# A change to a kernel

A Trainium2 kernel in Tile. Each change is traced through the code before it is run; then its result is given, and at the end why.

## The inputs

From the reference program:

~~~python
kernel_name = 'mk_macaron_d4_jaxref_r8_82cc13'
~~~

The reference program's inputs, by name, type and shape:

~~~text
L0_attn_x: float32 [2, 512, 256]
L0_attn_q_w: float32 [256, 256]
L0_attn_k_w: float32 [256, 256]
L0_attn_v_w: float32 [256, 256]
L0_attn_g_w: float32 [256, 256]
L0_attn_out_w: float32 [256, 256]
L0_attn_fc1_w: float32 [256, 1024]
L0_attn_fc1_b: float32 [1024]
L0_attn_fc2_w: float32 [1024, 256]
L0_attn_fc2_b: float32 [256]
L0_attn_retn_norm_w: float32 [256]
L0_attn_final_norm_w: float32 [256]
L0_ffn_wg_router: float32 [32, 256]
L0_ffn_w_gate: float32 [32, 256, 176]
L0_ffn_w_up: float32 [32, 256, 176]
L0_ffn_w_down: float32 [32, 176, 256]
L0_ffn_ws_gate: float32 [256, 352]
L0_ffn_ws_up: float32 [256, 352]
L0_ffn_ws_down: float32 [352, 256]
L1_attn_Wq: float32 [256, 256]
L1_attn_bq: float32 [256]
L1_attn_Wk: float32 [256, 256]
L1_attn_bk: float32 [256]
L1_attn_Wv: float32 [256, 256]
L1_attn_bv: float32 [256]
L1_attn_Wo: float32 [256, 256]
L1_attn_bo: float32 [256]
L1_attn_Wi: float32 [256, 1]
L1_attn_bi: float32 [1]
L1_ffn_weight: float32 [256, 256]
L1_ffn_bias: float32 [256]
L2_attn_W_in: float32 [256, 1288]
L2_attn_conv_w: float32 [768, 4]
L2_attn_conv_b: float32 [768]
L2_attn_dt_bias: float32 [8]
L2_attn_A_log: float32 [8]
L2_attn_D_param: float32 [8]
L2_attn_norm_w: float32 [512]
L2_attn_W_out: float32 [512, 256]
L2_ffn_wg: float32 [256, 8]
L2_ffn_W: float32 [8, 256, 256]
L2_ffn_b: float32 [8, 256]
L3_attn_in_proj_w: float32 [256, 8512]
L3_attn_conv_w: float32 [4352, 4]
L3_attn_conv_b: float32 [4352]
L3_attn_dt_bias: float32 [64]
L3_attn_A_log: float32 [64]
L3_attn_D_param: float32 [64]
L3_attn_norm_w: float32 [4096]
L3_attn_out_proj_w: float32 [4096, 256]
L3_ffn_gate_w: float32 [8, 256]
L3_ffn_w1: float32 [8, 256, 176]
L3_ffn_w2: float32 [8, 176, 256]
L3_ffn_w3: float32 [8, 256, 176]
L3_ffn_sw1: float32 [256, 176]
L3_ffn_sw2: float32 [176, 256]
L3_ffn_sw3: float32 [256, 176]
~~~

## The kernel

This version passes the check below. Parts that the changes do not touch are left out, as marked.

~~~python
from contextlib import ExitStack, contextmanager, nullcontext
from functools import partial
from itertools import groupby
import numpy as np
import concourse.bass as bass
import concourse.tile as tile
from concourse import mybir
F32 = mybir.dt.float32
AF = mybir.ActivationFunctionType
ALU = mybir.AluOpType
AX = mybir.AxisListType
I32 = mybir.dt.int32
PSUM = bass.MemoryType.PSUM
DRAM = bass.MemoryType.DRAM
P = 128
B, S, D = 2, 512, 256
T = B * S
NC = T // P
CB = S // P
KD = D // P
EPS = 1e-5
NH, DH = 16, 16
WCOLS = 3072
_CST = {}
def _const_array():
    p = np.arange(P)[:, None]
    f = np.arange(P)[None, :]
    parts = {
# ... lines 29 to 38 left out
    at, out = 0, []
# ... lines 40 to 45 left out
def _retention_tables():
# ... lines 47 to 52 left out
    norm = np.sqrt(np.cumsum(np.exp(i * decay), 0))
# ... lines 54 to 56 left out
    for base in (cos, sin * sign):
        rows = [(base[:, None, :] * g[:, :, None]).reshape(S, D) for g in (qf, kf)]
# ... lines 59 to 62 left out
class Net:
    def __init__(self, ctx, tc, a, out):
# ... lines 65 to 67 left out
        self.dram = ctx.enter_context(tc.tile_pool(name="hbm", bufs=1, space=DRAM))
        self.turn, self.calls = 0, 0
# ... lines 70 to 89 left out
    def row(self, name, n=D, pool=None):
        t = (pool or self.keep).tile([P, n], F32, name="row_" + name)
        self.nc.gpsimd.dma_start(t, self.a[name].partition_broadcast(P))
        return t
# ... lines 94 to 97 left out
    def evac(self, out, in_):
        self.turn ^= 1
        if self.turn:
# ... lines 101 to 104 left out
    def in_order(self, tail, engines=("PE", "Activation", "DVE", "Pool")):
        traced = self.nc.cur_bb.bb.instructions
        last = traced[-1]
        yield
        start = next(k for k in reversed(range(len(traced))) if traced[k] is last) + 1
        for i in traced[start:]:
            e = i.engine.name
            if e in engines:
                if e in tail:
                    self.tc.add_manual_dep(
                        i,
                        tail[e].name,
                        mybir.DependencyInfo(mybir.DependencyClass.NoSync, mybir.DependencyReason.DATA),
                        reason="in_order",
                    )
                tail[e] = i
    def rsqrt(self, out, in_, scale=1.0):
        self.nc.scalar.activation(out, in_, AF.Sqrt, bias=self.eps, scale=scale)
        self.nc.vector.reciprocal(out, out)
    def settle(self, b):
        if b in self.pending:
            self.pending.pop(b)()
# ... lines 127 to 130 left out
    def transpose_tokens(self, src, dst, psum, half):
        for k in range(KD):
            ps = psum.tile([P, S], F32, tag="mm", name="ps_tr")
            for j in range(CB):
                self.nc.tensor.transpose(
                    ps[:, j * P : (j + 1) * P], src[:, j, k * P : (k + 1) * P], self.ident
                )
            self.evac(dst[:, k, half * S : (half + 1) * S], ps)
    def moments(self, pool, b):
        nc = self.nc
        self.settle(b)
        st = pool.tile([P, CB, 6], F32, name=f"ln_st{b}")
        mv = pool.tile([P, CB, 2], F32, name=f"ln_mv{b}")
        for cc in range(CB):
# ... lines 145 to 147 left out
    def layernorm(self, pool, xn, b):
        nc = self.nc
        mv = self.moments(pool, b)
        rstd = pool.tile([P, CB], F32, name=f"ln_rstd{b}")
        nc.gpsimd.tensor_scalar(rstd, mv[:, :, 1], EPS, None, ALU.add)
        nc.gpsimd.tensor_tensor(rstd, rstd, self.mhalf, ALU.pow)
        for cc in range(CB):
            c = b * CB + cc
            nc.vector.tensor_scalar(
                xn[:, cc, :], self.x[:, c, :], mv[:, cc, 0:1], rstd[:, cc : cc + 1], ALU.subtract, ALU.mult
            )
# ... lines 159 to 169 stand in the diff
        nc.scalar.activation(out, h, AF.Square)
        nc.vector.tensor_reduce(r, out, AX.X, ALU.add)
        self.rsqrt(r, r, scale=1.0 / D)
        for c in range(NC):
            nc.vector.scalar_tensor_tensor(out[:, c, :], h[:, c, :], r[:, c : c + 1], w, ALU.mult, ALU.mult)
# ... lines 175 to 194 left out
    def logits(self, pool, psum, xT, wT, e):
        lg = pool.tile([P, NC, e], F32, name="lg")
        ps = psum.tile([P, NC, e], F32, tag="mm", name="ps_lg")
        for c in range(NC):
            for k in range(KD):
                self.nc.tensor.matmul(
                    ps[:, c, :], xT[:, k, c * P : (c + 1) * P], wT[:, k, :], start=(k == 0), stop=(k == KD - 1)
# ... lines 202 to 204 left out
    def router_weights(self, pool, psum, hbm, e):
        nc = self.nc
        w = pool.tile([e, D], F32, name="router")
        nc.sync.dma_start(w, hbm)
        wT = pool.tile([P, KD, e], F32, name="routerT")
        ps = psum.tile([P, KD, e], F32, tag="mm", name="ps_rt")
        for k in range(KD):
# ... lines 212 to 230 stand in the diff
        acc = [psA.tile([P, 2, D], F32, tag="acc", name=f"acc{i}") for i in range(2)]
        def front(gv, uv, bw):
            pg = psM.tile([P, S], F32, tag="mm", name="pg")
            pu = psM.tile([P, S], F32, tag="mm", name="pu")
            for ps, wv in ((pg, gv), (pu, uv)):
                for k in range(KD):
                    nc.tensor.matmul(ps[:bw], wv[:, k, :], xT[:, k, cols], start=(k == 0), stop=(k == KD - 1))
            s = work.tile([P, S], F32, tag="s", name="s")
            h = work.tile([P, S], F32, tag="h", name="h")
            nc.scalar.activation(s[:bw], pg[:bw], AF.Silu)
            nc.vector.scalar_tensor_tensor(h[:bw], s[:bw], scale, pu[:bw], ALU.mult, ALU.mult)
            return h
        def back(h, dv, bw, first, last):
            for tc_ in range(CB):
                nc.tensor.matmul(
                    acc[tc_ // 2][:, tc_ % 2, :],
                    h[:bw, tc_ * P : (tc_ + 1) * P],
                    dv,
# ... lines 249 to 253 left out
        for n, (gv, uv, dv, bw) in enumerate(blocks):
            h = front(gv, uv, bw)
            if pending is not None:
                back(*pending)
            pending = (h, dv, bw, n == 0, n == len(blocks) - 1)
        back(*pending)
        for i in range(2):
            c0 = half * CB + 2 * i
            nc.vector.tensor_tensor(self.x[:, c0 : c0 + 2, :], self.x[:, c0 : c0 + 2, :], acc[i], ALU.add)
    def comb_transposed(self, pool, psum, comb, groups):
        ct = pool.tile([8, groups, T], F32, name="combT")
        for g in range(groups):
            for half in range(B):
                ps = psum.tile([8, S], F32, tag="mm", name="ps_ct")
# ... lines 268 to 271 left out
                self.evac(ct[:, g, half * S : (half + 1) * S], ps)
        return ct
    def slot_lists(self, sb, tp, psM, mask, e, n, cap, r):
        nc = self.nc
        LO, CT = 32, 32
        HI = n // LO
        ET = CT // HI
        NG = e // (ET * P // CT)
# ... lines 280 to 283 left out
        pos = psM.tile([P, NC + 1, e], F32, tag="mm", name="ps_pos")
# ... lines 285 to 288 left out
        row = tp.tile([P, NC, e], F32, name="sl_row")
        for c in range(NC):
            nc.vector.tensor_tensor_scan(row[:, c, :], self.ones[:, :e], mask[:, c, :], 0.0, ALU.mult, ALU.add)
        nc.vector.tensor_tensor(row, row, first.unsqueeze(2).to_broadcast([P, NC, e]), ALU.add)
        full = sb.tile([P, 1], F32, name="sl_full")
        nc.vector.tensor_reduce(full, pos[:, NC, :], AX.X, ALU.max)
# ... lines 295 to 322 left out
        ps = psM.tile([P, NG, LO, ET], F32, tag="mm", name="ps_sl")
# ... lines 324 to 343 left out
        pt = psM.tile([P, NG, P // 4], F32, tag="mm", name="ps_slt")
# ... lines 345 to 351 left out
        get = sb.tile([P, nt], I32, name="sl_get")
# ... lines 353 to 358 left out
    def experts_sparse(self, ew, ps, xes, table, rows, lists, w, ex, f, tiles, per, ahead=4, wp=None):
        nc = self.nc
        get, put = lists
        FH = f // 2
        g, up, down = w
# ... lines 364 to 438 left out
        st, held = {}, {}
# ... lines 440 to 460 left out
    def moe(self, pre, names, E, F, K, FS, PER, tiles, cap, r, scores, scale):
# ... lines 462 to 465 left out
        with ExitStack() as es:
            lists = es.enter_context(tc.tile_pool(name="f0li", bufs=1))
            table = self.dram.tile([T, RW], F32, name=f"table{self.calls}")
            rows = self.dram.tile([r * T, D], F32, name=f"rows{self.calls}")
# ... lines 470 to 473 left out
            with ExitStack() as fs:
                psA = fs.enter_context(tc.tile_pool(name="f0a", bufs=2, space=PSUM))
                psM = fs.enter_context(tc.tile_pool(name="f0m", bufs=4, space=PSUM))
                psL = fs.enter_context(tc.tile_pool(name="f0l", bufs=2, space=PSUM))
                xT = fs.enter_context(tc.tile_pool(name="xT", bufs=1)).tile([P, KD, T], F32, name="xT")
                work = fs.enter_context(tc.tile_pool(name="f0w", bufs=2))
                sb = fs.enter_context(tc.tile_pool(name="f0", bufs=1))
                with tc.tile_pool(name="ln", bufs=1) as lp:
                    tv = table[:, :D].rearrange("(b c p) d -> b p c d", p=P, b=B)
                    rT = self.router_weights(sb, psM, router, E)
                    tail = {}
                    with self.in_order(tail, ("PE",)):
                        for b in range(B):
                            xn = lp.tile([P, CB, D], F32, name=f"xn{b}")
# ... lines 488 to 499 left out
                get, put, full = self.slot_lists(lists, sb, psL, mask, E, PER * P, cap, r)
# ... lines 501 to 514 left out
            with tc.tile_pool(name="f0p", bufs=1, space=PSUM) as psE:
# ... lines 516 to 519 left out
            with tc.tile_pool(name="f0q", bufs=1, space=PSUM) as psE:
                some = nc.values_load(over[0:1, 0:1], min_val=0, max_val=1)
                wp = es.enter_context(tc.tile_pool(name="f0o", bufs=3))
                with tc.If(some > 0):
                    rest = list(range(len(tiles), -(-cap // P)))
                    self.experts_sparse(ew, psE, xes, *args, rest, PER, ahead=0, wp=wp)
        def add_rows(b):
            for c0 in range(b * CB, (b + 1) * CB, 2):
# ... lines 528 to 530 left out
                for i in range(2):
                    y, xc, n = y2[:, i], self.x[:, c0 + i, :], K
# ... lines 533 to 539 left out
    def l0_ffn(self):
        nc = self.nc
        E, K = 32, 6
# ... lines 543 to 562 left out
    def l0_weights(self):
        with self.tc.tile_pool(name="l0keep", bufs=1) as sb:
# ... lines 565 to 575 left out
    def l0_attn(self):
        nc, tc, a = self.nc, self.tc, self.a
        pre = "L0_attn_"
        HQ = 32
        NQ = P // HQ
        NG = NH // NQ
        assert NQ == NG
        with ExitStack() as es:
            sb = es.enter_context(tc.tile_pool(name="a0", bufs=1))
            wk = es.enter_context(tc.tile_pool(name="a0w", bufs=2))
            psS = es.enter_context(tc.tile_pool(name="a0s", bufs=1, space=PSUM))
            psM = es.enter_context(tc.tile_pool(name="a0m", bufs=3, space=PSUM))
# ... lines 588 to 598 left out
            def scales(b):
                bs = slice(b * CB, (b + 1) * CB)
# ... lines 601 to 608 left out
            for i in range(2):
                ts.append(sb.tile([P, 2, NH, HQ], F32, name=f"t{i}"))
                nc.gpsimd.memset(ts[i], 0.0)
            for i in range(4):
                vas.append(sb.tile([P, NH, HQ], F32, name=f"va{i}"))
                nc.gpsimd.memset(vas[i], 0.0)
                nc.gpsimd.memset(vas[i][:, :, DH : DH + 1], 1.0)
            for i in range(3):
                kvs.append(sb.tile([P, NG, P], F32, name=f"kv{i}"))
                nc.gpsimd.memset(kvs[i], 0.0)
            S_ = [dict() for _ in range(NC)]
            def norm(c):
                hn = wk.tile([P, D], F32, tag="hn", name="hn")
                nc.vector.tensor_scalar(
                    hn, self.x[:, c, :], mvs[c // CB][:, c % CB, 0:1], rr[:, c : c + 1], ALU.subtract, ALU.mult
                )
                nc.scalar.activation(
                    h0[:, c, :], self.x[:, c, :], AF.Identity, bias=nb[:, c : c + 1], scale=rstd[:, c : c + 1]
                )
                pt = psM.tile([P, KD, P], F32, tag="mm", name="pt_h")
                for k in range(KD):
                    nc.tensor.transpose(pt[:, k, :], hn[:, k * P : (k + 1) * P], self.ident)
                hT = wk.tile([P, KD, P], F32, tag="hT", name="hT")
                for k in range(KD):
                    nc.scalar.mul(hT[:, k, :], pt[:, k, :], nw[:, k : k + 1])
                S_[c]["hT"] = hT
            def project(c):
                cc, hT = c % CB, S_[c].pop("hT")
                pq = psM.tile([P, 2 * D], F32, tag="mm", name="pq")
                for k in range(KD):
                    nc.tensor.matmul(pq, hT[:, k, :], w1[:, k, 0:2, :], start=(k == 0), stop=(k == KD - 1))
                pv = psM.tile([P, 2, D], F32, tag="mm", name="pv")
# ... lines 641 to 664 left out
            def turn(c):
                cc, t, va = c % CB, S_[c].pop("t"), S_[c]["va"]
                for n, name in ((1, "kT"), (0, "qT")):
                    pt = psM.tile([P, NG, P], F32, tag="mm", name="pt_" + name)
                    for g in range(NG):
                        nc.tensor.transpose(
                            pt[:, g, :], t[:, n, g * NQ : (g + 1) * NQ, :].rearrange("p h d -> p (h d)"), self.ident
                        )
                    S_[c][name] = wk.tile([P, NG, P], F32, tag=name, name=name)
                    nc.scalar.copy(S_[c][name], pt)
                if cc < CB - 1:
                    kv, old = kvs[c % 3], kvs[(c - 1) % 3]
                    pk = psM.tile([P, NG, P], F32, tag="mm", name="pkv")
                    for g in range(NG):
                        nc.tensor.matmul(
                            pk[:, g, :],
                            t[:, 1, g * NQ : (g + 1) * NQ, :].rearrange("p h d -> p (h d)"),
                            va[:, g * NQ : (g + 1) * NQ, :],
                            start=True,
                            stop=True,
                        )
                    for r in range(NQ):
                        q = slice(r * HQ, (r + 1) * HQ)
                        if cc == 0:
                            nc.vector.tensor_copy(kv[q, :, q], pk[q, :, q])
                        else:
                            nc.vector.tensor_tensor(kv[q, :, q], pk[q, :, q], old[q, :, q], ALU.add)
# ... lines 692 to 735 left out
                pt = psM.tile([P, NG, P], F32, tag="mm", name="pt_o")
# ... lines 737 to 760 left out
                pt = psM.tile([P, KD, P], F32, tag="mm", name="pt_d")
# ... lines 762 to 766 left out
            def out(c):
                odT = S_[c].pop("odT")
                pw = psM.tile([P, D], F32, tag="mm", name="pw")
                for k in range(KD):
                    nc.tensor.matmul(pw, odT[:, k, :], w1[:, k, 4, :], start=(k == 0), stop=(k == KD - 1))
                xc, hc = self.x[:, c, :], h0[:, c, :]
# ... lines 773 to 778 left out
            def mlp_in(b):
                bs = slice(b * CB, (b + 1) * CB)
# ... lines 781 to 788 left out
                    pt = psM.tile([P, CB, P], F32, tag="mm", name="pt_m")
# ... lines 790 to 792 left out
            def mlp_up(b, fs):
                if b not in gTs:
                    gTs[b] = wk.tile([P, NF, S], F32, tag="gT", name="gT", bufs=1)
                for f in fs:
                    pf = psS.tile([P, S], F32, tag=f"s{f % 4}", name="pf")
                    for k in range(KD):
                        nc.tensor.matmul(
                            pf, w2[:, k, f * P : (f + 1) * P], mT[b][:, k, :], start=(k == 0), stop=(k == KD - 1)
                        )
                    nc.scalar.activation(gTs[b][:, f, :], pf, AF.Gelu_apprx_tanh, bias=fb1[:, f : f + 1])
# ... lines 803 to 805 left out
                    py = psS.tile([P, D], F32, tag=f"s{cc % 4}", name="py")
# ... lines 807 to 812 left out
            norm(0)
# ... lines 814 to 818 left out
            for s in range(NC + 4):
                if 0 <= s - 2 < NC:
                    scores(s - 2)
                if s + 1 < NC:
                    norm(s + 1)
# ... lines 824 to 834 left out
                if 0 <= s - 1 < NC:
                    turn(s - 1)
# ... lines 837 to 844 left out
    def l1_ffn_ahead(self):
        nc, tc = self.nc, self.tc
        self.bwT = self.keep.tile([P, KD, D], F32, name="bwT")
        self.hb = self.row("L1_ffn_bias")
        with tc.tile_pool(name="f1p", bufs=1) as sb, tc.tile_pool(name="f1pm", bufs=2, space=PSUM) as psM:
# ... lines 850 to 854 left out
            bw = sb.tile([P, KD, D], F32, name="bw")
            nc.vector.tensor_scalar(bw, w, 0.0, 2.0, ALU.is_ge, ALU.mult)
            for c in range(KD):
                nc.vector.tensor_scalar(bw[:, c, :], bw[:, c, :], -1.0, al[:, c : c + 1], ALU.add, ALU.mult)
            nc.vector.tensor_tensor(bw, bw, w, ALU.subtract)
            nc.vector.tensor_tensor(bw, bw, w, ALU.add)
            for k in range(KD):
                ps = psM.tile([P, D], F32, tag="mm", name="ps_bw")
                for c in range(KD):
                    nc.tensor.transpose(ps[:, c * P : (c + 1) * P], bw[:, c, k * P : (k + 1) * P], self.ident)
                nc.vector.tensor_scalar(self.bwT[:, k, :], ps, 0.5, None, ALU.mult)
            nc.vector.tensor_scalar(self.hb, self.hb, 0.5, None, ALU.mult)
    def l1_ffn(self):
# ... lines 868 to 874 stand in the diff
                nc.vector.tensor_tensor(xb, xb, self.hb.unsqueeze(1).to_broadcast([P, CB, D]), ALU.add)
                for c in range(b * CB, (b + 1) * CB):
                    ps = psM.tile([P, D], F32, tag="mm", name="ps_y")
                    for k in range(KD):
                        nc.tensor.matmul(
                            ps, xT[:, k, c * P : (c + 1) * P], self.bwT[:, k, :], start=(k == 0), stop=(k == KD - 1)
                        )
                    nc.vector.tensor_tensor(self.x[:, c, :], self.x[:, c, :], ps, ALU.add)
    def l1_attn(self):
# ... lines 884 to 889 left out
        with ExitStack() as es:
            psS = es.enter_context(tc.tile_pool(name="a1s", bufs=1, space=PSUM))
            psM = es.enter_context(tc.tile_pool(name="a1m", bufs=2, space=PSUM))
            sb = es.enter_context(tc.tile_pool(name="a1", bufs=1))
            wt = self.w("w4")[:, : KD * 4 * D].rearrange("p (k n d) -> p k n d", k=KD, n=4)
            for n, name in enumerate(("Wq", "Wk", "Wv", "Wo")):
# ... lines 896 to 899 left out
            bv, bo, bi = self.row(pre + "bv"), self.row(pre + "bo"), self.row(pre + "bi", 1)
            before = sb.tile([P, CB, S], F32, name="before")
# ... lines 902 to 905 left out
            xn = sb.tile([P, NC, D], F32, name="xn")
            xT = sb.tile([P, KD, T], F32, name="xT")
            for b in range(B):
                xr = xn[:, b * CB : (b + 1) * CB, :]
                self.layernorm(sb, xr, b)
                self.transpose_tokens(xr, xT, psM, b)
                xb = self.x[:, b * CB : (b + 1) * CB, :]
                nc.vector.tensor_tensor(xb, xb, bo.unsqueeze(1).to_broadcast([P, CB, D]), ALU.add)
            pi = psM.tile([P, NC], F32, tag="mm", name="pi")
            for c in range(NC):
                for k in range(KD):
                    nc.tensor.matmul(
                        pi[:, c : c + 1],
                        xT[:, k, c * P : (c + 1) * P],
# ... lines 920 to 931 left out
            for b in range(B):
                bs = slice(b * CB, (b + 1) * CB)
                pb = psM.tile([P, S], F32, tag="mm", name="pb")
# ... lines 935 to 964 left out
                    pq = psM.tile([P, S], F32, tag="mm", name="pq")
# ... lines 966 to 978 left out
                px = psM.tile([P, KD + 1, P], F32, tag="mm", name="px")
# ... lines 980 to 999 left out
                pk = psM.tile([P, KD, P], F32, tag="mm", name="pk")
# ... lines 1001 to 1020 left out
                pv = psM.tile([P, D], F32, tag="mm", name="pv")
# ... lines 1022 to 1032 left out
            NQ = NH // Q
# ... lines 1034 to 1050 left out
            def turn(n):
                p = st[n]
                pt = psS.tile([P, Q, P], F32, name=f"ps_t{n % 2}")
                for h in range(Q):
                    nc.tensor.transpose(pt[:, h, :], p[:, h, :], self.ident)
                pT = sb.tile([P, Q, P], F32, name=f"pT{n % 2}")
                nc.scalar.copy(pT, pt)
                st[n] = pT
            def values(n):
# ... lines 1060 to 1062 left out
                pT = st.pop(n)
# ... lines 1064 to 1067 left out
                if q == NQ - 1:
                    finish(c, po.pop(c))
            def finish(c, pc):
                em = sb.tile([P, NH], F32, tag="em", name="em", bufs=2)
                nc.scalar.activation(em, mx[:, c, :], AF.Exp, scale=-1.0)
# ... lines 1073 to 1079 left out
            def project(c):
                of = outs.pop(c)
                pt = psM.tile([P, KD, P], F32, tag="mm", name="pt2")
# ... lines 1083 to 1086 left out
                pw = psM.tile([P, D], F32, tag="mm", name="pw")
# ... lines 1088 to 1092 left out
            for n in range(N + 5):
# ... lines 1094 to 1097 left out
                if 0 <= n - 2 < N:
                    turn(n - 2)
# ... lines 1100 to 1102 left out
    def l2_weights(self):
        nc, tc, a = self.nc, self.tc, self.a
        E = 8
        pre = "L2_ffn_"
        self.mixer_constants("L2_attn_", 8)
        with tc.tile_pool(name="f2keep", bufs=1) as keep:
# ... lines 1109 to 1113 left out
            with tc.tile_pool(name="f2pm", bufs=4, space=PSUM) as psM:
# ... lines 1115 to 1120 left out
                            ps = psM.tile([P, 2, KD, P], F32, tag="mm", name="ps_w8")
# ... lines 1122 to 1128 left out
                                ps.rearrange("p e c d -> p (e c d)"),
                            )
            yield
    def l2_ffn(self):
        nc, tc = self.nc, self.tc
# ... lines 1134 to 1140 stand in the diff
            lg = self.logits(sb, psM, xT, self.wg8, E)
            m = sb.tile([P, NC], F32, name="m")
            oh = sb.tile([P, NC, E], F32, name="oh")
            bc = m.unsqueeze(2).to_broadcast([P, NC, E])
            nc.vector.tensor_reduce(m, lg, AX.X, ALU.max)
            nc.vector.tensor_tensor(oh, lg, bc, ALU.is_equal)
            nc.vector.tensor_tensor(lg, lg, bc, ALU.subtract)
            nc.scalar.activation(lg, lg, AF.Exp)
# ... lines 1149 to 1156 left out
            for c in range(NC):
                cs = slice(c * P, (c + 1) * P)
                xc = self.x[:, c, :]
                pb = psM.tile([P, D], F32, tag="mm", name="pb")
                nc.tensor.matmul(pb, combT[:, 0, cs], self.b8, start=True, stop=True)
                nc.vector.tensor_tensor(xc, xc, pb, ALU.add)
                for e2 in range(E // 2):
                    ps = psM.tile([P, 2, D], F32, tag="mm", name="ps_y")
                    for k in range(KD):
                        nc.tensor.matmul(
                            ps, xT[:, k, cs], self.w8T[:, k, 2 * e2 : 2 * e2 + 2, :], start=(k == 0), stop=(k == KD - 1)
                        )
                    for e in range(2):
                        ei = 2 * e2 + e
                        nc.vector.scalar_tensor_tensor(
                            xc, ps[:, e, :], lg[:, c, ei : ei + 1], xc, ALU.mult, ALU.add
                        )
    def mixer_constants(self, pre, nh):
        nc, tc, a = self.nc, self.tc, self.a
        NX = nh * 64 // P
        R = NX + 2
        prm = self.keep.tile([P, 2, nh], F32, name=pre + "prm")
        for n, name in enumerate(("dt_bias", "A_log")):
            nc.sync.dma_start(prm[:, n, :], a[pre + name].partition_broadcast(P))
        cols = self.keep.tile([P, 7, R], F32, name=pre + "cols")
        with tc.tile_pool(name=pre + "c", bufs=1) as sb, tc.tile_pool(name=pre + "cp", bufs=1, space=PSUM) as ps:
            cw = sb.tile([R, P, 4], F32, name="cwr")
            nc.sync.dma_start(cw, a[pre + "conv_w"].rearrange("(m p) w -> m p w", p=P))
            v = sb.tile([R, 3, P], F32, name="vr")
            nc.vector.memset(v, 0.0)
            nc.sync.dma_start(v[:, 0, :], a[pre + "conv_b"].rearrange("(m p) -> m p", p=P))
            nc.sync.dma_start(v[:NX, 1, :], a[pre + "norm_w"].rearrange("(m p) -> m p", p=P))
            d = sb.tile([NX, 2], F32, name="dr")
            nc.sync.dma_start(d, a[pre + "D_param"].rearrange("(m two) -> m two", two=2))
            nc.vector.tensor_copy(
                v[:NX, 2, :].rearrange("m (two d) -> m two d", two=2), d.unsqueeze(2).to_broadcast([NX, 2, P // 2])
            )
            pt = ps.tile([P, 7, R], F32, name="pt_c")
            for w in range(4):
                nc.tensor.transpose(pt[:, w, :], cw[:, :, w], self.ident[:R, :R])
# ... lines 1197 to 1200 left out
    wb = None
    def mamba_ahead(self, pre, win, nh):
        NB = 2 * P + nh
        self.wb = self.w("wb")[:, : KD * NB].rearrange("p (k f) -> p k f", k=KD)
        self.nc.sync.dma_start(self.wb, self.a[pre + win][:, 2 * nh * 64 :].rearrange("(k p) f -> p k f", p=P))
    def mamba(self, pre, win, wout, nh):
        nc, tc, a = self.nc, self.tc, self.a
        HP, HG = 64, 8
        DI = nh * HP
        NG = nh // HG
        GC = HG * HP
# ... lines 1212 to 1221 stand in the diff
            if self.wb is None:
                self.mamba_ahead(pre, wname, nh)
            wb, self.wb = self.wb, None
            cw, cb, nw, dcol, prm = self.mix
            cw = cw.rearrange("p w m -> p m w")
            top = psA.tile([P, P], F32, name="top")
            nc.vector.memset(top, TOP)
            M = psA.tile([P, CB, P], F32, name="M")
            dt = sb.tile([P, NC, nh], F32, name="dt")
            dA = sb.tile([P, NC, nh], F32, name="dA")
            dec = sb.tile([P, NC, nh], F32, name="dec")
# ... lines 1233 to 1239 stand in the diff
                d, da = dt[:, bs, :], dA[:, bs, :]
                sh = [P, CB, nh]
                t1 = wk.tile(sh, F32, tag="dt1", name="dt1", bufs=1)
                t2 = wk.tile(sh, F32, tag="dt2", name="dt2", bufs=1)
                pd = psM.tile(sh, F32, tag="mm", name="pd")
                for cc in range(CB):
                    c = b * CB + cc
                    for k in range(KD):
                        nc.tensor.matmul(
                            pd[:, cc, :], xT[:, k, c * P : (c + 1) * P], wb[:, k, 2 * P :], start=(k == 0), stop=(k == KD - 1)
                        )
                nc.vector.tensor_tensor(t1, pd, prm[:, 0, :].unsqueeze(1).to_broadcast(sh), ALU.add)
                nc.vector.scalar_tensor_tensor(t2, t1, -1.0, t1, ALU.mult, ALU.min)
                if b == 0:
# ... lines 1254 to 1261 stand in the diff
                nc.vector.scalar_tensor_tensor(
                    da, d, -1.0, nA.unsqueeze(1).to_broadcast(sh), ALU.mult, ALU.mult
                )
                nc.vector.tensor_scalar(t1, d, 1e-18, None, ALU.max)
                nc.scalar.activation(jb[:, bs, :], t1, AF.Ln)
                cr = wk.tile([nh, 2, S], F32, tag="cr", name="cr", bufs=1)
                ps = psM.tile([nh, S], F32, tag="mm", name="ps_row")
                for cc in range(CB):
                    nc.tensor.matmul(
                        ps[:, cc * P : (cc + 1) * P],
                        dA[:, b * CB + cc, :],
                        self.c["le"][:, :P],
# ... lines 1274 to 1290 stand in the diff
                    nc.scalar.activation(out[:, bs, :], ps, AF.Exp)
                nc.vector.tensor_tensor(dec[:, bs, :], dec[:, bs, :], d, ALU.mult)
            def conv(wv, m, b, out):
                pp = psM.tile([P, S], F32, tag="mm", name="pp")
                for k in range(KD):
# ... lines 1296 to 1316 stand in the diff
                for cc in range(CB):
                    cs = slice(b * S + cc * P, b * S + (cc + 1) * P)
                    bt = BTs[b][:, cc * P : (cc + 1) * P]
                    nc.tensor.transpose(pb[:, cc, :], bt, self.ident)
                    nc.tensor.matmul(pm[:, cc, :], bt, CT[:, cs], start=True, stop=True)
                nc.scalar.copy(Bt[:, b * CB : (b + 1) * CB, :], pb)
                m = wk.tile([P, CB, P], F32, tag="xd", name="Msb")
                nc.vector.tensor_tensor(
                    m, pm, self.c["le"][:, :P].unsqueeze(1).to_broadcast([P, CB, P]), ALU.mult
                )
                nc.scalar.copy(M, m)
            def bp(t):
                return t.unsqueeze(2).to_broadcast([P, HG, HP])
            wxs = {}
            def fetch_wx(b, g):
                wxs[b, g] = wk.tile([P, KD, GC], F32, tag="wx", name="wx")
                nc.sync.dma_start(
                    wxs[b, g], win[:, DI + g * GC : DI + (g + 1) * GC].rearrange("(k p) f -> p k f", p=P)
                )
            def new_unit(b, g):
# ... lines 1337 to 1339 left out
                u["wx"] = wxs.pop((b, g))
                u["wo"] = wt[:, KD * GC : KD * GC + NM * D].rearrange("p (c d) -> p c d", d=D)
                gc = slice(g * GC, (g + 1) * GC)
                nc.sync.dma_start(u["wz"], win[:, gc].rearrange("(k p) f -> p k f", p=P))
                nc.sync.dma_start(u["wo"], wout[gc, :].rearrange("(c p) d -> p c d", p=P))
                u["xt"] = self.w("xt")[:, : CB * GC].rearrange("p (c f) -> p c f", c=CB)
                u["xc"] = wk.tile([P, NM, S], F32, tag="xc", name="xc")
                u["state"] = wk.tile([P, HG, HP], F32, tag="state", name="state")
# ... lines 1348 to 1358 stand in the diff
                    nc.tensor.transpose(pt[:, cc, :], u["xc"][:, m, cc * P : (cc + 1) * P], self.ident)
                nc.scalar.copy(u["xt"][:, :, m * P : (m + 1) * P], pt)
                n = u["g"] * NM + m
                nc.scalar.mul(u["xc"][:, m, :], u["xc"][:, m, :], dcol[:, n : n + 1])
            def fetch(u, cc):
                c = u["b"] * CB + cc
                k = {"u": u, "cc": cc, "c": c, "hs": slice(u["g"] * HG, (u["g"] + 1) * HG)}
                if cc % 2 == 0:
# ... lines 1367 to 1377 stand in the diff
                for h in range(HG):
                    n = k["u"]["g"] * HG + h
                    nc.vector.scalar_tensor_tensor(
                        k["lm"][:, h, :], k["lm"][:, h, :], jb[:, k["c"], n : n + 1], top, ALU.add, ALU.min
                    )
            def raised(k):
                nc.scalar.activation(k["lm2"], k["lm2"], AF.Exp)
            def masked(k):
                nc.vector.tensor_tensor(
                    k["lm"], k["lm"], M[:, k["cc"], :].unsqueeze(1).to_broadcast([P, HG, P]), ALU.mult
                )
            def from_start(k):
                if k["cc"] > 0:
                    ct = CT[:, k["c"] * P : (k["c"] + 1) * P].unsqueeze(1).to_broadcast([P, HG, P])
                    nc.gpsimd.tensor_tensor(k["ce"], k["ce"], ct, ALU.mult)
            def z_gate(k):
                u, c = k["u"], k["c"]
                pz = psM.tile([P, NM, P], F32, tag="mm", name="pz")
                for m in range(NM):
                    for kk in range(KD):
                        nc.tensor.matmul(
                            pz[:, m, :],
                            u["wz"][:, kk, m * P : (m + 1) * P],
                            xT[:, kk, c * P : (c + 1) * P],
# ... lines 1402 to 1404 left out
                k["sg"] = wk.tile([P, NM, P], F32, tag="sg", name="sg")
                nc.scalar.activation(k["sg"], pz, AF.Silu)
            def to_end(k):
                u, c = k["u"], k["c"]
                if k["cc"] < CB - 1:
                    k["xd"] = wk.tile([P, HG, HP], F32, tag="xd", name="xd")
                    x3 = u["xt"][:, k["cc"], :].rearrange("p (h d) -> p h d", h=HG)
                    nc.gpsimd.tensor_tensor(k["xd"], x3, bp(dec[:, c, k["hs"]]), ALU.mult)
            def main(k):
                u, cc, c, state = k["u"], k["cc"], k["c"], k["u"]["state"]
                py = k["py"] = psA.tile([P, NM, P], F32, name="py")
                for m in range(NM):
                    srcs = [(u["xt"][:, cc, :], k["lm"])]
                    if cc > 0:
                        srcs.append((state.rearrange("p h d -> p (h d)"), k["ce"]))
                    for n, (w, v) in enumerate(srcs):
# ... lines 1421 to 1432 left out
            def new_state(k):
                cc, c, state = k["cc"], k["c"], k["u"]["state"]
                if cc < CB - 1:
                    pst = psM.tile([P, HG, HP], F32, tag="mm", name="pst")
# ... lines 1437 to 1442 left out
            def gate(k):
                u, cc, py = k["u"], k["cc"], k["py"]
                y = k["y"] = wk.tile([P, NM, P], F32, tag="y", name="y")
                nc.vector.tensor_tensor(y, u["xc"][:, :, cc * P : (cc + 1) * P], py, ALU.add)
                nc.gpsimd.tensor_tensor(y, y, k["sg"], ALU.mult)
            def squares(k):
# ... lines 1449 to 1452 left out
                else:
                    sq = wk.tile([P, GC], F32, tag="sq", name="sq")
# ... lines 1455 to 1457 left out
            def project(k):
                u, cc = k["u"], k["cc"]
                for m in range(NM):
                    nc.tensor.matmul(
# ... lines 1462 to 1465 left out
                        stop=(u["g"] == NG - 1 and m == NM - 1),
                        skip_group_check=True,
                    )
            def add_row(b):
                pr = psM.tile([P, CB], F32, tag="mm", name="pr")
                for cc in range(CB):
                    for m in range(NM):
                        nc.tensor.matmul(
# ... lines 1474 to 1477 left out
                            stop=(m == NM - 1),
                        )
                rs = wk.tile([P, CB], F32, tag="rs", name="rs")
                self.rsqrt(rs, pr, scale=1.0 / DI)
                for cc in range(CB):
                    xc = self.x[:, b * CB + cc, :]
                    nc.vector.scalar_tensor_tensor(
                        xc, yacc[cc // 2][:, cc % 2, :], rs[:, cc : cc + 1], xc, ALU.mult, ALU.add
                    )
            assert NM == CB
            us = {}
            order = [(b, g) for b in range(B) for g in range(NG)]
            steps = [(n, cc) for n in range(len(order)) for cc in range(CB)]
            NS = len(steps)
            def unit(n):
                if n not in us:
                    us[n] = new_unit(*order[n])
                return us[n]
            ks, lms = {}, {}
# ... lines 1497 to 1523 stand in the diff
                last = order[n] == (0, NG - 1)
                k, ahead = ks[s], s + 2 < NS
                with self.in_order(tail):
                    if s > 0:
                        squares(ks[s - 1])
                    if cc == 0 and n + 2 < len(order):
                        fetch_wx(*order[n + 2])
                    chunk(s + 3)
                    if cc % 2 and ahead:
# ... lines 1533 to 1539 stand in the diff
                    z_gate(k)
                    to_end(k)
                    if rest:
                        rest()
                        back = (us[n + 1], cc)
                    if cc % 2 and ahead:
                        raised(ks[s + 1])
                    elif cc % 2 == 0:
                        masked(ks[s + 1])
                    if s + 1 < NS:
                        from_start(ks[s + 1])
                    main(k)
                    gate(k)
                    if cc % 2 == 0 and ahead:
                        exponents(ks[s + 2])
                    if s > 0:
                        project(ks.pop(s - 1))
                if s > 0 and n and cc == 0 and order[n][1] == 0:
                    add_row(order[n - 1][0])
# ... lines 1559 to 1569 stand in the diff
    def l2_attn(self):
        self.mamba("L2_attn_", "W_in", "W_out", 8)
    def l3_attn_ahead(self):
        self.mamba_ahead("L3_attn_", "in_proj_w", 64)
    def l3_attn(self):
        self.mamba("L3_attn_", "in_proj_w", "out_proj_w", 64)
    def store(self):
        for b in range(B):
            self.settle(b)
# ... lines 1579 to 1586 left out
def macaron_kernel(tc, a, out, stages=STAGES):
    with ExitStack() as ctx:
        net = Net(ctx, tc, a, out)
        at = 0
# ... lines 1591 to 1593 left out
        for layer, parts in groupby(stages, lambda s: s[:2]):
            with getattr(net, layer + "_weights", nullcontext)():
                for s in parts:
                    at += 1
                    net.ahead = getattr(net, stages[at] + "_ahead", None) if at < len(stages) else None
# ... lines 1599 to 1618 left out
~~~

## The check

Each version is built for the chip and then run in the instruction-level simulator with its race detector on. The run must end, and the outputs must be finite and agree with the reference within bounds. A version can fail by a data race, a semaphore race, a deadlock, NaN or inf, wrong values, a read of memory that it has not written, or a refusal by the build. The simulator fills memory that was never written with NaN and refuses most reads of bytes that still belong to an earlier tile. Tile gives a tile its slot at its first write; tiles of one tag take their slots in the order in which the code first writes them, while other ready work may be reordered; a deadlock over slots is found when the kernel is built.

## Change 1, to the kernel above

~~~diff
--- before.py
+++ after.py
@@ -159,11 +159,16 @@
     def layernorm_T(self, es, psum):
         xT = es.enter_context(self.tc.tile_pool(name="xT", bufs=1)).tile([P, KD, T], F32, name="xT")
         p = es.enter_context(self.tc.tile_pool(name="ln", bufs=1))
+        xns = {}
+        def norm(b):
+            xns[b] = p.tile([P, CB, D], F32, tag="xn", name="xn")
+            self.layernorm(p, xns[b], b)
+        def turn(b):
+            self.transpose_tokens(xns.pop(b), xT, psum, b)
         def row(b):
-            xn = p.tile([P, CB, D], F32, tag="xn", name="xn")
-            self.layernorm(p, xn, b)
-            self.transpose_tokens(xn, xT, psum, b)
-        return xT, row
+            norm(b)
+            turn(b)
+        return xT, row, norm, turn
     def rms(self, pool, out, h, w):
         nc = self.nc
         r = pool.tile([P, NC], F32, tag="rms", name="rms")
@@ -212,19 +217,22 @@
             nc.tensor.transpose(ps[:, k, :], w[:, k * P : (k + 1) * P], self.ident[:e, :e])
         nc.vector.tensor_copy(wT, ps)
         return wT
-    def load_shared(self, g, up, down, f, bw=88):
+    def load_shared(self, g, up, down, f):
         nc = self.nc
+        n = -(-f // P)
+        bw = P if n > 2 else f // n
         w = self.w("wsh")
         gv = w[:, : KD * f].rearrange("p (k f) -> p k f", k=KD)
         uv = w[:, KD * f : 2 * KD * f].rearrange("p (k f) -> p k f", k=KD)
-        dv = w[:bw, 2 * KD * f : 2 * KD * f + f // bw * D].rearrange("p (c d) -> p c d", d=D)
+        dv = w[:, 2 * KD * f : 2 * KD * f + n * D].rearrange("p (c d) -> p c d", d=D)
         nc.sync.dma_start(gv, g.rearrange("(k p) f -> p k f", p=P))
         nc.sync.dma_start(uv, up.rearrange("(k p) f -> p k f", p=P))
-        nc.sync.dma_start(dv, down.rearrange("(c p) d -> p c d", p=bw))
-        return [
-            (gv[:, :, i * bw : (i + 1) * bw], uv[:, :, i * bw : (i + 1) * bw], dv[:, i, :], bw)
-            for i in range(f // bw)
-        ]
+        full = f // bw
+        nc.sync.dma_start(dv[:bw, :full], down[: full * bw].rearrange("(c p) d -> p c d", p=bw))
+        if full < n:
+            nc.sync.dma_start(dv[: f - full * bw, full], down[full * bw :])
+        at = [(i * bw, min((i + 1) * bw, f)) for i in range(n)]
+        return [(gv[:, :, a:b], uv[:, :, a:b], dv[: b - a, i, :], b - a) for i, (a, b) in enumerate(at)]
     def shared_unit(self, work, psA, psM, xT, blocks, half, scale):
         nc = self.nc
         cols = slice(half * S, (half + 1) * S)
@@ -868,7 +876,7 @@
         nc, tc = self.nc, self.tc
         with ExitStack() as es:
             psM = es.enter_context(tc.tile_pool(name="f1m", bufs=8, space=PSUM))
-            xT, row = self.layernorm_T(es, psM)
+            xT, row, norm, turn = self.layernorm_T(es, psM)
             for b in range(B):
                 row(b)
                 xb = self.x[:, b * CB : (b + 1) * CB, :]
@@ -1134,7 +1142,7 @@
         E = 8
         with ExitStack() as es:
             psM = es.enter_context(tc.tile_pool(name="f2m", bufs=8, space=PSUM))
-            xT, row = self.layernorm_T(es, psM)
+            xT, row, norm, turn = self.layernorm_T(es, psM)
             for b in range(B):
                 row(b)
             sb = es.enter_context(tc.tile_pool(name="f2", bufs=1))
@@ -1212,10 +1220,11 @@
         NM = GC // P
         NX = DI // P
         TOP = 85.0
+        few = NG == 1
         wname, win, wout = win, a[pre + win], a[pre + wout]
         with ExitStack() as es:
             psM = es.enter_context(tc.tile_pool(name=pre + "m", bufs=3, space=PSUM))
-            xT, row = self.layernorm_T(es, psM)
+            xT, row, norm, turn = self.layernorm_T(es, psM)
             sb = es.enter_context(tc.tile_pool(name=pre + "s", bufs=1))
             dram = es.enter_context(tc.tile_pool(name=pre + "h", bufs=1, space=DRAM))
             psA = es.enter_context(tc.tile_pool(name=pre + "a", bufs=1, space=PSUM))
@@ -1233,7 +1242,7 @@
             cd = sb.tile([P, NC, nh], F32, name="cd")
             jb = sb.tile([P, NC, nh], F32, name="jb")
             nA = sb.tile([P, nh], F32, name="nA")
-            rows = dram.tile([2, NG, NC, HG * P], F32, name="rows")
+            rows = dram.tile([2, NC, nh * P], F32, name="rows")
             wk = es.enter_context(tc.tile_pool(name=pre + "w", bufs=2))
             def decay_sums(b):
                 bs = slice(b * CB, (b + 1) * CB)
@@ -1254,8 +1263,10 @@
                     nc.scalar.activation(nA, prm[:, 1, :], AF.Exp)
                 nc.vector.tensor_scalar(d, t1, 0.0, None, ALU.max)
                 nc.scalar.activation(t1, t2, AF.Exp)
+                yield
                 nc.vector.tensor_scalar(t2, t1, 1.0, None, ALU.add)
                 nc.scalar.activation(da, t2, AF.Ln)
+                yield
                 nc.vector.scalar_tensor_tensor(t2, t2, -1.0, t1, ALU.add, ALU.subtract)
                 nc.vector.tensor_tensor(d, d, t2, ALU.subtract)
                 nc.vector.tensor_tensor(d, d, da, ALU.add)
@@ -1274,17 +1285,18 @@
                         start=True,
                         stop=True,
                     )
+                yield
                 nc.vector.tensor_copy(cr[:, 0, :], ps)
                 nc.scalar.activation(cr[:, 1, :], ps, AF.Exp)
-                for g in range(NG):
-                    for i in range(2):
-                        nc.sync.dma_start(
-                            rows[i, g, bs].rearrange("c (h t) -> h c t", t=P),
-                            cr[g * HG : (g + 1) * HG, i, :].rearrange("h (c t) -> h c t", t=P),
-                        )
+                for i in range(2):
+                    nc.sync.dma_start(
+                        rows[i, bs].rearrange("c (h t) -> h c t", t=P),
+                        cr[:, i, :].rearrange("h (c t) -> h c t", t=P),
+                    )
                 ps = psM.tile(sh, F32, tag="mm", name="ps_cum")
                 nc.tensor.matmul(ps, self.c["le"][:, :P], da, start=True, stop=True)
                 nc.vector.tensor_tensor(jb[:, bs, :], jb[:, bs, :], ps, ALU.subtract)
+                yield
                 for out, lhsT in ((dec, self.c["gt"]), (cd, self.ones)):
                     ps = psM.tile(sh, F32, tag="mm", name="ps_dec")
                     nc.tensor.matmul(ps, lhsT, da, start=True, stop=True)
@@ -1296,21 +1308,22 @@
                     nc.tensor.matmul(
                         pp, wv[:, k, :], xT[:, k, b * S : (b + 1) * S], start=(k == 0), stop=(k == KD - 1)
                     )
-                acc = wk.tile([P, S], F32, tag="cacc", name="cacc")
+                acc = wk.tile([P, S], F32, tag="cacc", name="cacc", bufs=2 if few else 3)
                 nc.scalar.mul(acc, pp, cw[:, m, 3:4])
-                for w in range(2, -1, -1):
-                    nc.vector.scalar_tensor_tensor(
-                        acc[:, 3 - w :], pp[:, : S - 3 + w], cw[:, m, w : w + 1], acc[:, 3 - w :], ALU.mult, ALU.add
-                    )
-                return lambda: nc.scalar.activation(out, acc, AF.Silu, bias=cb[:, m : m + 1])
+                def taps():
+                    for w in range(2, -1, -1):
+                        nc.vector.scalar_tensor_tensor(
+                            acc[:, 3 - w :], pp[:, : S - 3 + w], cw[:, m, w : w + 1], acc[:, 3 - w :], ALU.mult, ALU.add
+                        )
+                return taps, lambda: nc.scalar.activation(out, acc, AF.Silu, bias=cb[:, m : m + 1])
             CT = sb.tile([P, T], F32, name="CT")
             Bt = sb.tile([P, NC, P], F32, name="Bt")
             BTs = {}
             def conv_b(b):
                 BTs[b] = wk.tile([P, S], F32, tag="BT", name="BT", bufs=1)
-                conv(wb[:, :, 0:P], NX, b, BTs[b])()
+                return conv(wb[:, :, 0:P], NX, b, BTs[b])
             def conv_c(b):
-                conv(wb[:, :, P : 2 * P], NX + 1, b, CT[:, b * S : (b + 1) * S])()
+                return conv(wb[:, :, P : 2 * P], NX + 1, b, CT[:, b * S : (b + 1) * S])
             def products(b):
                 pb = psM.tile([P, CB, P], F32, tag="mm", name="pb")
                 pm = psM.tile([P, CB, P], F32, tag="mm", name="pm")
@@ -1348,11 +1361,11 @@
                 return u
             def prep_front(u, m):
                 wo, g = u["wo"], u["g"]
-                silu = conv(u["wx"][:, :, m * P : (m + 1) * P], g * NM + m, u["b"], u["xc"][:, m, :])
+                taps, silu = conv(u["wx"][:, :, m * P : (m + 1) * P], g * NM + m, u["b"], u["xc"][:, m, :])
                 def rest():
                     nc.scalar.mul(wo[:, m, :], wo[:, m, :], nw[:, g * NM + m : g * NM + m + 1])
                     silu()
-                return rest
+                return taps, rest
             def prep_back(u, m):
                 pt = psM.tile([P, CB, P], F32, tag="mm", name="pt")
                 for cc in range(CB):
@@ -1367,11 +1380,12 @@
                     lms[u["b"], u["g"]] = wk.tile([P, 2, HG, P], F32, tag="lm", name="lm")
                 k["lm2"] = lms[u["b"], u["g"]]
                 k["lm"] = k["lm2"][:, cc % 2]
-                nc.sync.dma_start(k["lm"].rearrange("p h t -> p (h t)"), rows[0, u["g"], c].partition_broadcast(P))
+                hp = slice(u["g"] * HG * P, (u["g"] + 1) * HG * P)
+                nc.sync.dma_start(k["lm"].rearrange("p h t -> p (h t)"), rows[0, c, hp].partition_broadcast(P))
                 if cc > 0:
                     k["ce"] = wk.tile([P, HG, P], F32, tag="ce", name="ce", bufs=3)
                     nc.sync.dma_start(
-                        k["ce"].rearrange("p h t -> p (h t)"), rows[1, u["g"], c].partition_broadcast(P)
+                        k["ce"].rearrange("p h t -> p (h t)"), rows[1, c, hp].partition_broadcast(P)
                     )
                 return k
             def exponents(k):
@@ -1497,27 +1511,70 @@
             def chunk(s):
                 if s < NS and s not in ks:
                     ks[s] = fetch(unit(steps[s][0]), steps[s][1])
-            row(0)
-            decay_sums(0)
-            conv_b(0)
-            conv_c(0)
-            for i in range(min(2, len(order))):
-                fetch_wx(*order[i])
-            unit(0)
-            for i in range(3):
-                chunk(i)
-            products(0)
-            for m in range(NM):
-                prep_front(us[0], m)()
-                if m:
-                    prep_back(us[0], m - 1)
-            for i in (0, 1):
-                exponents(ks[i])
-            raised(ks[0])
-            back = (us[0], NM - 1)
-            row(1)
-            decay_sums(1)
+            def both(parts):
+                for p in parts:
+                    p()
+            later = {}
             tail = {}
+            with self.in_order(tail, ("PE", "Activation", "DVE")):
+                row(0)
+                fetch_wx(*order[0])
+                d0, d1 = decay_sums(0), decay_sums(1)
+                next(d0)
+                if few:
+                    row(1)
+                bt, bs_ = conv_b(0)
+                bt()
+                next(d0)
+                ct, cs_ = conv_c(0)
+                self.settle(1)
+                ct()
+                next(d0)
+                if few:
+                    bs_()
+                    cs_()
+                unit(0)
+                fetch_wx(*order[1])
+                pf = [prep_front(us[0], 0)]
+                pf[0][0]()
+                next(d0)
+                next(d0, None)
+                if few:
+                    next(d1)
+                    next(d1)
+                else:
+                    bs_()
+                    cs_()
+                for i in range(3):
+                    chunk(i)
+                pf.append(prep_front(us[0], 1))
+                products(0)
+                pf[1][0]()
+                pf[0][1]()
+                pf[1][1]()
+                prep_back(us[0], 0)
+                pf.append(prep_front(us[0], 2))
+                pf[2][0]()
+                pf[2][1]()
+                prep_back(us[0], 1)
+                if few:
+                    next(d1)
+                    next(d1)
+                    next(d1, None)
+                exponents(ks[0])
+                exponents(ks[1])
+                pf.append(prep_front(us[0], 3))
+                pf[3][0]()
+                pf[3][1]()
+                raised(ks[0])
+                prep_back(us[0], 2)
+                back = (us[0], NM - 1)
+                if not few:
+                    later[0] = [lambda: norm(1)]
+                    later[1] = [lambda: turn(1), lambda: next(d1)]
+                    later[2] = [lambda: next(d1), lambda: next(d1)]
+                    later[3] = [lambda: next(d1)]
+                    later[4] = [lambda: next(d1, None)]
             for s in range(NS):
                 n, cc = steps[s]
                 nxt = n + 1 < len(order)
@@ -1533,7 +1590,10 @@
                         exponents(ks[s + 2])
                     elif cc % 2 == 0:
                         masked(k)
-                    rest = prep_front(unit(n + 1), cc) if nxt else None
+                    rest = None
+                    if nxt:
+                        taps, rest = prep_front(unit(n + 1), cc)
+                        taps()
                     if back:
                         prep_back(*back)
                         back = None
@@ -1559,11 +1619,12 @@
                 with self.in_order(tail):
                     new_state(k)
                     if last and cc == 0:
-                        conv_b(1)
+                        both(conv_b(1))
                     elif last and cc == 1:
-                        conv_c(1)
+                        both(conv_c(1))
                     elif last and cc == CB - 1:
                         products(1)
+                    both(later.get(s, ()))
             squares(ks[NS - 1])
             project(ks.pop(NS - 1))
             add_row(B - 1)
~~~

### Trace

1. Hunks in diff order.
 - `layernorm_T` splits `row` into `norm` and `turn`; tag "xn" is kept; it returns four values.
 - `load_shared` uses blocks of P rows when n > 2, else f // n; a tail DMA fills `dv`; region "wsh".
 - `l1_ffn` and `l2_ffn` unpack four values.
 - `mamba` adds `few`; `rows` becomes [2, NC, nh*P].
 - `decay_sums` becomes a generator with yields; its DMAs into `rows` shrink to two.
 - `conv` returns `(taps, silu)`; "cacc" gets 2 or 3 buffers.
 - `conv_b`, `conv_c`, `prep_front` return the parts; `fetch` slices `rows` by `hp`.
 - The prologue is rewritten under `in_order` for PE, Activation and DVE; `later` puts batch 1's work into steps 0 to 4.
 - The loop calls `taps()`, `both(conv_b(1))`, `both(conv_c(1))` and `later`.

2. `norm` stores `xns[b]` and `turn` pops it. For b=0, `row(0)` does both at once. For `few`, `row(1)` follows. Otherwise `norm(1)` runs in step 0 and `turn(1)` in step 1. Printed "xn" uses have bufs=1: the second tile's first write waits for batch 0's transposes, which stand earlier in the code. All printed callers of `layernorm_T` unpack four values. This place is sound.

3. `load_shared` with sample sizes. f=176 gives n=2, bw=88, full=2 and no tail. f=704 gives n=6, bw=128, full=5, and a tail of 704-640=64 rows: `dv[:64, 5]` from `down[640:]`, both [64, 256]. The list ends with (640, 704), so the last block takes `dv[:64, 5, :]` with width 64. Are unwritten partitions 64 to 127 of slot 5 read? `h[:bw, ...]` and `dv` both use 64 partitions, `ps[:bw]` and `s[:bw]` likewise. No. The width n*D is 1536 columns against 8*256=2048 before, so the region shrinks here. The call sites are left out; their argument list cannot be checked.

4. `rows`: `rows[i, bs]` is [4, nh*128], rearranged to [nh, 4, 128]; `cr[:, i, :]` is [nh, 512], rearranged to [nh, 4, 128]. The shapes match for nh=8 and 64. The reader takes `rows[0, c, hp]` with hp = g*1024 to (g+1)*1024, that is heads 8g to 8g+7, each 128 long: the same data as the old `[i, g, c]`. For g=7, hp ends at 8192 = 64*128. In bounds.

5. Does each generator get exactly its number of `next` calls? There are four yields (after Exp, after Ln, after the `ps_row` matmuls, after the `jb` subtraction), so five calls finish it. d0: after `row(0)`, after `bt()`, after `ct()`, after `pf[0][0]()`, then `next(d0, None)`: five. d1 with `few`: two, then two and `next(d1, None)`: five. d1 otherwise: step 1 one, step 2 two, step 3 one, step 4 `next(d1, None)`: five. No StopIteration escapes, and the last part, which writes `dec` and `cd`, does run.

6. Single-buffer tiles "dt1", "dt2", "cr" of d1: does d1 start before d0 ends? In both branches the first `next(d1)` follows `next(d0, None)`. `nA` is written by d0's first part. The slot waits point backward in code order.

7. Producers before readers in the prologue. `fetch_wx(*order[0])` precedes `unit(0)`, which pops it. `chunk(i)` reads `rows` after d0's fourth part has issued both writes. `products(0)` reads `BTs[0]` and `CT`; `bs_()` and `cs_()` stand before it in both branches. `exponents(ks[0])` reads `jb` after d0's subtraction. `prep_back(us[0], 0)` follows `pf[0][1]()`, `prep_back(.., 1)` follows `pf[1][1]()`, and `prep_back(.., 2)` follows pf[2]'s silu; column 3 goes to `back`, taken in step 0. All four `wo` scalings are before the loop, hence before `project`.

8. "cacc" slots, as deferred silus hold them. `few`: accumulators b and c are live together, 2 of 2, freed by `bs_()`, `cs_()` before pf[0]; then pf[0] and pf[1] are live, 2 of 2, and both silus precede pf[2]. Otherwise b, c and pf[0] are live, 3 of 3, with `bs_()`, `cs_()` before pf[1]. In the loop, `rest()` runs inside the step and `both(conv_b(1))` after it. Every new first write has its freeing reader earlier in the code. This would have locked with 2 buffers for nh=64; `bufs=2 if few else 3` closes it. Growth is one [128, 512] fp32 tile, 2048 bytes per partition, in the nh=64 layer; the total cannot be formed from the printed lines.

9. PSUM tag "mm" has bufs=3 in `mamba`. Worst prologue moment: `pf.append(prep_front(us[0], 1))` leaves its pp unread by taps, then `products(0)` needs pb and pm: three live. Is another held? d0 has ended, and with `few` d1 has passed two parts, whose pd was read by `t1`. So exactly 3 of 3; pb and pm are read by the copy and the mask before `pf[1][0]()`, which needs neither slot. DVE order (mask, then taps) agrees with that.

10. The `ps_row` tile crosses a yield. In d0 it is held while pf[0]'s pp lives: two live. With `few`, d1's third and fourth parts are adjacent. Otherwise it is written at the end of step 2 and read at the end of step 3. Step 3 has cc=3, so `new_state` allocates no pst; pp is read by `taps()`, pt by its copy, pz by Silu, each inside the step. Two remaining slots serve them in turn, since a tile's readers precede the tile two places later. Does the manual ordering invert any of this? `in_order` adds edges from earlier to later traced instructions only, so with backward slot waits no cycle forms.

11. Batch 1's data for nh=64: NG=8, so unit 8 begins at step 32. `chunk(s + 3)` fetches c=4 at step 29, `prep_front(unit(8))` reads `xT`'s second half from step 28, `conv_b(1)` runs at step 28 and `products(1)` at step 31. `turn(1)` ran at step 1 and d1 ended at step 4. For nh=8, order has two units: step 0 already reads `xT` for batch 1 and step 1 fetches c=4; `row(1)` and all of d1 are in the prologue. A first read before a write does not arise.

12. `settle(1)` moves ahead of `ct()`; its pending body is partly left out. `settle` pops the entry, so `moments(…, 1)` later finds nothing, and the residual is added before `norm(1)` reads `self.x`. In the `few` case `row(1)` has already called `settle(1)`.

13. Engines and memories: the taps still read PSUM on VectorE, one PSUM input each, and no new GpSimd operand lies in PSUM, where the Trainium skill says GpSimd has no access. Accesses to the tiles of split functions remain Tile's to order.

14. Weighing: no fault follows from the printed lines. The riskiest new access is `ps_row` held across step 3 with two slots left, closed by the in-step readers of pp, pt and pz; next is the third live "cacc", closed by its third buffer. What remains open is the unseen space total and the unseen settle body. The forecast is a pass.

Verdict before the run: it passes the check (chance of passing: 83 in 100).

### Result

The version passed the check. It also gave the right result on a Trainium2 chip.

## Why change 1 passed

A near version deadlocked:

~~~text
DeadlockException: Deadlock detected!
Tile pm_9702 (needed by I-9704, InstMatmult from kernel.py::1335) is waiting for a slot of tag 'mm' of pool 'L2_attn_m' (bufs=3); all of that tag's slots are held by pb_9701, pp_9696, ps_row_9682.
If the tiles on a line above must be live at the same time, raise bufs= for their tag or give some of them another tag.
  line 1677, in kernel: nc, arrays = build(inputs)
  line 1672, in build: with tile.TileContext(nc) as tc:
~~~

From that version to this one (the hunks that bear on the fault; 5 others are left out):

~~~diff
--- before.py
+++ after.py
@@ -1541,5 +1541,4 @@
                 next(d0, None)
                 if few:
-                    next(d1)
                     next(d1)
                     next(d1)
@@ -1560,4 +1559,5 @@
                 prep_back(us[0], 1)
                 if few:
+                    next(d1)
                     next(d1)
                     next(d1, None)
~~~

The weakest place is tag "mm" in the prologue of the `few` layer, where `psM` has `bufs=3`. `pf.append(prep_front(us[0], 1))` leaves its pp waiting for `pf[1][0]()`, and `products(0)` then writes pb and pm: three tiles, three slots.

Nothing else may be held there. Before that point the `few` branch calls `next(d1)` twice. These two parts end at the yields after Exp and after Ln, so their pd has already been read into t1. The third part, which fills `ps_row` and yields with it unread, comes only after `prep_back(us[0], 1)`. The fourth part, which reads it, follows immediately.

The near version called `next(d1)` three times before `products(0)`. `ps_row` was then also live, and its readers stood behind the fourth call, later in the code. The message names this: pool 'L2_attn_m', "bufs=3", slots held by pb, pp and `ps_row`, with pm waiting.

The deciding rule is that, where `in_order` holds the engines to the order of the code as here, tiles of one tag first written before any of their holders is released need one slot each if every one of those releases waits, by data or by its engine's order, behind the last of these first writes. It follows from the message together with the code. The printed hunks move only the third `next(d1)` behind `prep_back(us[0], 1)`; the five hunks left out cannot be checked here.

The trace in hindsight. Step 9 decided it: with `few`, d1 "has passed two parts", so pp, pb and pm fill exactly 3 of 3. Step 10 adds that the third and fourth parts are adjacent. Step 14 ranks the `ps_row` held across loop step 3 of the larger layer as riskiest, while the near version broke at the place step 9 had closed. Step 3's sizes are samples, and its call sites are left out. Step 12 rests on the unseen settle body, and step 10 on partly unseen lines such as `squares`. The result settles the open doubts of space and of `settle(1)` for this version; the chip run gave the right result as well.

To carry over. When a function is split into a generator, list the PSUM tiles that stay unread across each yield, and count them with the tiles of the same tag that are live at the same time before the next resume against that tag's bufs.
